# A change to a kernel

A Trainium2 kernel in Tile for eight cores. Each change is traced through the code before it is run; then its result is given, and at the end why.

## The inputs

From the reference program:

~~~python
kernel_name = 'mk_seq_preln_d2_jaxref_r8_10a7f3'
~~~

The reference program's inputs, by name, type and shape, before any split over the cores:

~~~text
L0_attn_x: bfloat16 [4, 512, 256]
L0_attn_Wq: bfloat16 [256, 256]
L0_attn_Wk: bfloat16 [256, 256]
L0_attn_Wv: bfloat16 [256, 256]
L0_attn_Wo: bfloat16 [256, 256]
L0_ffn_W_up: bfloat16 [1024, 256]
L0_ffn_W_gate: bfloat16 [1024, 256]
L0_ffn_W_down: bfloat16 [256, 1024]
L1_attn_w_qkv: bfloat16 [768, 256]
L1_attn_b_qkv: bfloat16 [768]
L1_attn_w_out: bfloat16 [256, 256]
L1_attn_b_out: bfloat16 [256]
L1_ffn_gate_w: bfloat16 [16, 256]
L1_ffn_gate_b: bfloat16 [16]
L1_ffn_w1_shared: bfloat16 [256, 176]
L1_ffn_w2_shared: bfloat16 [176, 256]
L1_ffn_w3_shared: bfloat16 [256, 176]
L1_ffn_w1_routed: bfloat16 [16, 256, 176]
L1_ffn_w2_routed: bfloat16 [16, 176, 256]
L1_ffn_w3_routed: bfloat16 [16, 256, 176]
~~~

## The kernel

This version passes the check below. Parts that the changes do not touch are left out, as marked.

~~~python
import contextlib
import numpy as np
import ml_dtypes
from concourse import mybir, bass
from concourse.libnrt import PhysicalAddress, logical_to_physical_core_id, get_dma_mask_from_physical
AF = mybir.ActivationFunctionType
ALU = mybir.AluOpType
ET = mybir.EngineType
BF = mybir.dt.bfloat16
HF = mybir.dt.float16
F32 = mybir.dt.float32
F32R = mybir.dt.float32r
U16 = mybir.dt.uint16
AX = mybir.AxisListType
ROUND = 192.0
SHIFT = 38.0
REC_LO, REC_HI = 1e-33, 1e32
W18 = 18
VS = 108
LNSET = "natural_log_exp_and_others"
def input_shard_spec():
    return {"L0_attn_x": (("core_a", "core_b"), None, None)}
def _rank(arm, r):
    phys = logical_to_physical_core_id(arm.logical - arm.logical % 8 + r, arm.node_id_4, trn_type="TRN2")
    return PhysicalAddress.from_phys(phys), get_dma_mask_from_physical(arm.pa.phys, phys)
def kernel(tc, ins, outs):
    nc = tc.nc
    G = [list(range(8))]
# ... lines 29 to 43 left out
    with contextlib.ExitStack() as st:
        wp = st.enter_context(tc.sbuf_pool(name="w", bufs=1))
        wk = st.enter_context(tc.sbuf_pool(name="work", bufs=2))
        psum = st.enter_context(tc.psum_pool(name="ps", bufs=1))
        early = contextlib.ExitStack()
        def pst(shape, dt, name, tag, at, bufs):
            return psum.tile(shape, dt, name=name, tag=tag, offset=2048 * at, bufs=bufs)
        ep = early.enter_context(tc.sbuf_pool(name="early", bufs=1))
        x_d = ins["L0_attn_x"]
        xa = ep.tile([128, 4, 256], BF, name="xa")
        xr = x_d[0].rearrange("(j p) d -> p j d", p=128)
        nc.sync.dma_start(out=xa[:, 0:2], in_=xr[:, 0:2])
        cst_s = wp.tile([128, 130], BF, name="cst")
# ... lines 57 to 60 left out
        def load_w(n, eng):
            wq[n] = ep.tile([128, 2, 256], BF, name=n)
            eng.dma_start(out=wq[n][:], in_=ins["L0_attn_" + n].rearrange("(c p) d -> p c d", p=128))
# ... lines 64 to 66 left out
        for n in ("W_up", "W_gate"):
            fw[n] = ep.tile([128, 8, 256], BF, name=n)
# ... lines 69 to 73 left out
        cmask = ep.tile([128, 64], BF, name="cmask")
        nc.sync.dma_start(out=cmask[:], in_=cm_d[bass.ds(sp_par, 1)].squeeze(0))
        fw["W_down"] = ep.tile([128, 2, 1024], BF, name="W_down")
        nc.sync.dma_start(out=fw["W_down"][:], in_=ins["L0_ffn_W_down"].rearrange("(c p) e -> p c e", p=128))
        xo = ep.tile([128, 2, 256], BF, name="xo")
        nc.sync.dma_start(out=xo[:], in_=x_d[0].rearrange("(t i two) d -> i two t d", two=2, i=128)[:, bass.ds(sp_par, 1)].squeeze(1))
        wqkv = wp.tile([128, 6, 256], BF, name="wqkv")
        nc.sync.dma_start(out=wqkv[:], in_=ins["L1_attn_w_qkv"].rearrange("(c p) d -> p c d", p=128))
        wout = wp.tile([128, 2, 256], BF, name="wout")
        nc.sync.dma_start(out=wout[:], in_=ins["L1_attn_w_out"].rearrange("(c p) d -> p c d", p=128))
        bqkv = wp.tile([128, 6], BF, name="bqkv")
        nc.sync.dma_start(out=bqkv[:], in_=ins["L1_attn_b_qkv"].rearrange("(c p) -> p c", p=128))
        bout = wp.tile([1, 256], BF, name="bout")
        nc.sync.dma_start(out=bout[:], in_=ins["L1_attn_b_out"][:].unsqueeze(0))
        gw = wp.tile([16, 256], BF, name="gw")
        nc.sync.dma_start(out=gw[:], in_=ins["L1_ffn_gate_w"][:, :])
        gb = wp.tile([1, 16], BF, name="gb")
        nc.sync.dma_start(out=gb[:], in_=ins["L1_ffn_gate_b"][:].unsqueeze(0))
        raw = {}
        for n in ("w1", "w3"):
            for c in range(2):
                raw[n, c] = wk.tile([128, 16, 176], BF, name="wraw", tag="wraw", bufs=2)
                nc.sync.dma_start(out=raw[n, c][:], in_=ins[f"L1_ffn_{n}_routed"].rearrange("e (c p) h -> c p e h", p=128)[c])
        w2r = wp.tile([128, 22, 256], BF, name="w2r")
        for e in range(16):
            nc.sync.dma_start(out=w2r[8 * e:8 * e + 8], in_=ins["L1_ffn_w2_routed"][e].rearrange("(c i) d -> i c d", i=8))
        w1s = wp.tile([128, 2, 176], BF, name="w1s")
        w3s = wp.tile([128, 2, 176], BF, name="w3s")
        w2s = wp.tile([88, 2, 256], BF, name="w2s")
# ... lines 103 to 105 left out
        zer = ep.tile([128, 512], BF, name="zer")
        nc.vector.memset(zer[:], 0.0)
        eps = wp.tile([128, 1], F32, name="eps")
        nc.vector.memset(eps[:], 1e-5)
        nhalf = wp.tile([128, 2], F32, name="nhalf")
        nc.vector.memset(nhalf[:], -0.5)
        shift = wp.tile([128, 1], F32, name="shift")
        nc.vector.memset(shift[:], -SHIFT)
        nround = wp.tile([128, 1], F32, name="nround")
        nc.vector.memset(nround[:], -ROUND)
        ones_b = wp.tile([128, 128], BF, name="ones_b")
        nc.vector.memset(ones_b[:], 1.0)
        ones_f = ep.tile([128, 128], F32, name="ones_f")
        nc.vector.memset(ones_f[:], 1.0)
        nc.scalar.preload_act_table_set(LNSET)
        identF = wp.tile([128, 128], F32, name="identF")
        hmF = wp.tile([128, 2], F32, name="hmF")
        vz = ep.tile([128, 4, VS * 16], F32R, name="vz")
        for j in range(4):
            nc.gpsimd.memset(vz[:, j].bitcast(F32), 0.0)
            nc.gpsimd.memset(vz[:, j].bitcast(F32).rearrange("p (n w) -> p n w", w=VS)[:, :, 16:17], 1.0)
        identH = wp.tile([128, 128], HF, name="identH")
        nc.gpsimd.tensor_copy(identH[:], ident)
        def rstd(out, var):
            nc.scalar.activation(out, var, AF.Ln, bias=eps[:])
            nc.scalar.activation(out, out, AF.Exp, scale=-0.5)
        def prstd(out, var):
            nc.gpsimd.tensor_scalar(out, var, 1e-5, None, ALU.add)
            nc.gpsimd.tensor_tensor(out, out, nhalf[:, 0:out.shape[1]], ALU.pow)
        def layernorm(x, out, prstd=prstd):
            s6 = wk.tile([128, 6], F32, name="s6", tag="s6", bufs=4)
            mv = wk.tile([128, 2], F32, name="mv", tag="mv", bufs=4)
            rs = wk.tile([128, 1], F32, name="rs", tag="rs", bufs=4)
            nc.vector.bn_stats(s6[:], x)
            nc.vector.bn_aggr(mv[:], s6[:])
            prstd(rs[:], mv[:, 1:2])
            nc.vector.tensor_scalar(out, x, mv[:, 0:1], rs[:], ALU.subtract, ALU.mult)
        xh = ep.tile([128, 2, 512], HF, name="xh")
        xl = ep.tile([128, 2, 512], HF, name="xl")
        kT = ep.tile([128, 2, 512], F32, name="kT")
        q2 = ep.tile([128, 2, 2, 256], F32, name="q2")
        x1 = wp.tile([128, 2, 256], F32, name="x1")
        wT = {n: ep.tile([128, 2, 256], BF, name=n + "T") for n in ("Wq", "Wk", "Wv")}
        woT = ep.tile([128, 2, 256], BF, name="woT")
        wuT = [[wp.tile([128, 2, 512], BF, name=f"wT{i}{h}") for h in range(2)] for i in range(2)]
        wdT = [wp.tile([128, 4, 256], BF, name=f"wdT{h}") for h in range(2)]
        sc = wp.tile([128, 3], F32, name="sc")
        isc = wp.tile([128, 3], F32, name="isc")
        part = wp.tile([128, 3], F32, name="part")
        FN = ("W_up", "W_gate", "W_down")
        def dummy(n, at=0):
            d = pst([128, 512], F32, "warm", f"warm{at}", at, 1)
            for _ in range(n):
                nc.tensor.matmul(d[:, 0:256], lhsT=zer[:, 0:128], rhs=zer[:, 0:256], start=True, stop=True)
        flag = wp.tile([1, 1], mybir.dt.int32, name="flag")
        inr = ep.tile([128, 2, 16], F32, name="inr")
        cnt = ep.tile([128, 1], F32, name="cnt")
        mark = wp.tile([128, 1], F32, name="mark")
        nc.gpsimd.memset(mark[:], 0.0)
        jk = ep.tile([128, 512], BF, name="jk")
        p4 = ep.tile([128, 3, 4], F32, name="p4")
        def absum(i, c, eng=nc.scalar):
            w = fw[FN[i]][:].rearrange("p a b -> p (a b)")[:, 512 * c:512 * c + 512]
            if eng is nc.scalar:
                nc.scalar.activation(jk[:], w, AF.Abs, accum_out=p4[:, i, c:c + 1])
            else:
                nc.vector.tensor_reduce(p4[:, i, c:c + 1], w, axis=AX.X, op=ALU.add, apply_absolute_value=True)
        x2 = wp.tile([128, 2, 256], F32, name="x2")
        hid = wp.tile([128, 2, 8, 128], HF, name="hid")
        def uunit(name):
            return pst([128, 2, 512], F32, name, "U", 0, 2)
        def bank(shape, dt, name):
            return pst(shape, dt, name, "B", 4, 2)
        def acc(i, name, n=256):
            return pst([128, n], F32, name, f"a{i}", 6 + i, 1)
        def ffn_ln(py_, between=None, gaps=()):
            gaps = list(gaps)
            mv = wk.tile([128, 2, 2], F32, name="mvb", tag="mvb")
            rs = [wk.tile([128, 1], F32, name="rsb", tag="rsb") for _ in range(2)]
            xb = wk.tile([128, 2, 256], HF, name="xb", tag="xb")
            for t in range(2):
                nc.vector.tensor_tensor(x1[:, t], py_[t], xo[:, t], ALU.add)
                if gaps:
                    gaps.pop(0)()
                s6 = wk.tile([128, 6], F32, name="s6", tag="s6", bufs=4)
                nc.vector.bn_stats(s6[:], x1[:, t])
                if gaps:
                    gaps.pop(0)()
                nc.vector.bn_aggr(mv[:, t], s6[:])
                rstd(rs[t][:], mv[:, t, 1:2])
            for t in range(2):
                if t == 1 and between:
                    between()
                nc.vector.tensor_scalar(xb[:, t], x1[:, t], mv[:, t, 0:1], rs[t][:], ALU.subtract, ALU.mult)
            nc.scalar.preload_act_table_set("silu_and_others")
            return xb
        def ffn_main(xb, side=None):
            xbT = []
            for t in range(2):
                pt = bank([128, 2, 128], HF, "ptb")
                for k in range(2):
                    nc.tensor.transpose(pt[:, k], xb[:, t, 128 * k:128 * k + 128], identH[:])
                xbT.append(wk.tile([128, 2, 128], HF, name="xbT", tag="xbT"))
                nc.vector.tensor_copy(xbT[t][:], pt[:])
            pdn = [acc(t, f"pdn{t}") for t in range(2)]
            def up(t, e):
                pu = uunit("pu")
                for s in range(2):
                    for i in range(4):
                        for k in range(2):
                            nc.tensor.matmul(pu[:, s, 128 * i:128 * i + 128], lhsT=wuT[s][e // 4][:, k, 128 * i:128 * i + 128],
                                             rhs=xbT[t][:, k], start=k == 0, stop=k == 1)
                su = wk.tile([128, 512], HF, name="su", tag="su")
                nc.scalar.activation(su[:], pu[:, 0], AF.Silu, scale=sc[:, 0:1])
                nc.vector.tensor_tensor(hid[:, t, e:e + 4].rearrange("p a b -> p (a b)"), pu[:, 1], su[:], ALU.mult)
            def down(t):
                for e in range(8):
                    nc.tensor.matmul(pdn[t][:], lhsT=hid[:, t, e], rhs=wdT[e // 4][:, e % 4], start=e == 0, stop=e == 7)
                nc.vector.scalar_tensor_tensor(x2[:, t], pdn[t][:], sgd[:], x1[:, t], ALU.mult, ALU.add)
            side = side or (lambda step: None)
            side(0)
            up(0, 0)
            side(1)
            up(0, 4)
            side(2)
            up(1, 0)
            side(3)
            up(1, 4)
            down(0)
            down(1)
        A1 = wp.tile([128, 2, 256], HF, name="A1")
        B1 = wp.tile([128, 2, 256], HF, name="B1")
        c1 = wp.tile([128, 2], F32, name="c1")
        woutT = wp.tile([128, 2, 256], BF, name="woutT")
        const_b = wp.tile([128, 256], F32, name="const_b")
        gbb = wp.tile([128, 16], F32, name="gbb")
        gwT = wp.tile([128, 2, 16], F32, name="gwT")
        bvb = wp.tile([128, 2, 128], BF, name="bvb")
        def attn1_weights():
            u = uunit("pab")
            for i, (w, r) in enumerate(((0, lambda k: wqkv[:, 2 + k, :]), (4, lambda k: woutT[:, k, :]))):
                for m in range(2):
                    for k in range(2):
                        nc.tensor.matmul(u[:, i, 256 * m:256 * m + 256], lhsT=wqkv[:, w + k, 128 * m:128 * m + 128], rhs=r(k), start=k == 0, stop=k == 1)
            return u
        def attn1_weights2():
            pK = acc(1, "pK", 512)
            for k in range(2):
                nc.tensor.matmul(pK[:, 0:256], lhsT=bvb[:, k], rhs=woutT[:, k, :], start=k == 0, stop=False)
            nc.tensor.matmul(pK[:, 0:256], lhsT=ones_b[0:1], rhs=bout[:], start=False, stop=True)
            nc.tensor.matmul(pK[:, 256:272], lhsT=ones_b[0:1], rhs=gb[:], start=True, stop=True)
            for m in range(2):
                for k in range(2):
                    nc.tensor.matmul(pK[:, 272 + m:273 + m], lhsT=wqkv[:, 2 + k, 128 * m:128 * m + 128], rhs=bqkv[:, k:k + 1], start=k == 0, stop=k == 1)
                nc.tensor.matmul(pK[:, 288 + 16 * m:304 + 16 * m], lhsT=gw[:, 128 * m:128 * m + 128], rhs=ident[0:16, 0:16], start=True, stop=True)
            def evac():
                nc.vector.tensor_copy(const_b[:], pK[:, 0:256])
                nc.vector.tensor_scalar(gbb[:], pK[:, 256:272], 0.5, None, ALU.add)
                nc.vector.tensor_scalar(c1[:], pK[:, 272:274], 1.0 / 16.0, None, ALU.mult)
                nc.vector.tensor_copy(gwT[:], pK[:, 288:320].rearrange("p (m e) -> p m e", m=2))
            return evac
# ... lines 267 to 269 left out
        if True:
            dummy(11)
            def w_transpose(n):
                pt = pst([128, 2, 2, 128], BF, "pt", "wt", 1, 2)
                for c in range(2):
                    for k in range(2):
                        nc.tensor.transpose(pt[:, k, c], wq[n][:, c, 128 * k:128 * k + 128], ident)
                return pt
            def w_evac(n, pt):
                if n == "Wv":
                    for k in range(2):
                        for c in range(2):
                            nc.scalar.copy(wT[n][:, k, 128 * c:128 * c + 128].rearrange("p (a r d) -> p a r d", a=2, r=4),
                                           pt[:, k, c].rearrange("p (r a d) -> p a r d", r=4, a=2))
                elif n == "Wo":
                    nc.scalar.copy(woT[:], pt[:].rearrange("p k c d -> p k (c d)"))
                else:
                    nc.scalar.copy(wT[n][:], pt[:].rearrange("p k c d -> p k (c d)"))
            s6 = ep.tile([128, 4, 6], F32, name="s6a")
            mv = ep.tile([128, 4, 2], F32, name="mva")
            rs = ep.tile([128, 4], F32, name="rsa")
            xns = {}
            def stats(j):
                nc.vector.bn_stats(s6[:, j], xa[:, j])
                nc.vector.bn_aggr(mv[:, j], s6[:, j])
            def rsp(jj):
                sl = slice(2 * jj, 2 * jj + 2)
                rstd(rs[:, sl], mv[:, sl, 1])
            def xnorm(j):
                xn = ep.tile([128, 256], F32, name="xn", tag="xn", bufs=4)
                xns[j] = xn
                nc.vector.tensor_scalar(xn[:], xa[:, j], mv[:, j, 0:1], rs[:, j:j + 1], ALU.subtract, ALU.mult)
            ptx = {}
            def xtrans(j):
                ptx[j] = pst([128, 2, 128], F32, "ptx", f"ptx{j}", (3, 4, 0, 7)[j], 1)
                for k in range(2):
                    nc.tensor.transpose(ptx[j][:, k], xns[j][:, 128 * k:128 * k + 128], identF[:])
                nc.scalar.copy(xh[:, :, 128 * j:128 * j + 128], ptx[j][:])
            def xlow(j):
                js = slice(128 * j, 128 * j + 128)
                nc.vector.tensor_tensor(xl[:, :, js], ptx[j][:], xh[:, :, js], ALU.subtract)
            pks = {}
            def kproj(m, h):
                ms = slice(128 * m, 128 * m + 128)
                hs = slice(256 * h, 256 * h + 256)
                if h == 0:
                    pks[m] = pst([128, 512], F32, "pk", "pk", 5, 3)
                i = 0
                for src in (xh, xl):
                    for k in range(2):
                        nc.tensor.matmul(pks[m][:, hs], lhsT=wT["Wk"][:, k, ms], rhs=src[:, k, hs], start=i == 0, stop=i == 3)
                        i += 1
                if h == 1:
                    nc.scalar.copy(kT[:, m], pks[m][:])
            def qproj(m):
                ms = slice(128 * m, 128 * m + 128)
                pq = pst([128, 512], F32, "pq", "pk", 5, 3)[:, 0:256]
                i = 0
                for src in (xh, xl):
                    for k in range(2):
                        rhs = src[:, k, :].rearrange("p (i two) -> p two i", two=2)[:, bass.ds(pe_par, 1)].squeeze(1)
                        nc.tensor.matmul(pq, lhsT=wT["Wq"][:, k, ms], rhs=rhs, start=i == 0, stop=i == 3)
                        i += 1
                nc.vector.tensor_scalar(q2[:, m, 0], pq, hmF[:, 0:1], None, ALU.mult)
                nc.scalar.activation(q2[:, m, 1], pq, AF.Copy, scale=hmF[:, 1:2])
            def vproj(j):
                pv = pst([128, 512], F32, "pv", "pk", 5, 3)[:, 0:256]
                i = 0
                for src in (xh, xl):
                    for k in range(2):
                        nc.tensor.matmul(pv, lhsT=src[:, k, 128 * j:128 * j + 128], rhs=wT["Wv"][:, k, :], start=i == 0, stop=i == 3)
                        i += 1
                nc.vector.tensor_copy(vz[:, j].rearrange("p (n w) -> p n w", w=VS)[:, :, 0:16], pv.rearrange("p (n d) -> p n d", n=16))
            stats(0)
            stats(1)
            rsp(0)
            nc.vector.tensor_copy(identF[:], ident)
            stats(2)
            stats(3)
            ptk = w_transpose("Wk")
            w_evac("Wk", ptk)
# ... lines 351 to 380 left out
        P = {}
        z = {}
        if True:
            def unit(name):
                return pst([128, 2, 512], F32, name, "S", 0, 3)
            def scores(m, kind):
# ... lines 387 to 389 left out
                if kind == "b2":
# ... lines 391 to 393 left out
                    for u in range(2):
                        p = ep.tile([128, 2, 2, 128], F32R, name="pb2", tag="pb2", bufs=3)
# ... lines 396 to 401 left out
                for u in range(2):
                    p = ep.tile([128, 2, 512], F32R, name="pbig", tag="pbig", bufs=4)
                    P[m, kind, u] = p
                    nc.scalar.activation(p[:], ps[u][:], AF.Exp, bias=shift[:])
            def mask(m, kind, mid=None):
                for u in range(2):
                    if u == 1 and mid:
# ... lines 409 to 418 left out
            def pv(m, kind):
                for rt in range(4):
# ... lines 421 to 425 left out
                    for a, j, lo, rhs in parts:
                        n = 8 * m + 4 * a + rt
                        g, i = n // 6, n % 6
                        M = W18 * (i + 1)
                        out = z[0][0:M, g, lo:256] if g < 2 else z[1][0:M, lo:256]
                        nc.tensor.matmul(out, lhsT=vz[:, j, VS * n - W18 * i:VS * n + W18], rhs=rhs, start=False, stop=False, skip_group_check=True)
            zs = ep.tile([108, 3, 256], F32, name="zs")
            zn = ep.tile([128, 2, 16, 16], F32, name="zn")
            zT = [ep.tile([128, 2, 2, 128], BF, name=f"zT{i}") for i in range(2)]
            den = ep.tile([128, 2, 16], F32, name="den")
            rec = ep.tile([128, 2, 16], F32, name="rec")
# ... lines 437 to 450 left out
            def wot(k):
                pt = unit("ptz")
                for t in range(2):
                    nc.tensor.transpose(pt[:, 0, 128 * t:128 * t + 128], zn[:, t, 8 * k:8 * k + 8].rearrange("p n d -> p (n d)"), identF[:])
                src = pt[:, 0, 0:256].rearrange("p (t q) -> p t q", t=2)
                nc.scalar.copy(zT[0][:, :, k], src)
                nc.vector.tensor_tensor(zT[1][:, :, k], src, zT[0][:, :, k], ALU.subtract)
            def wom(t, k, i, py):
                nc.tensor.matmul(py[:, t], lhsT=zT[i][:, t, k], rhs=woT[:, k], start=False, stop=False, skip_group_check=True)
            def tscale(i):
                pm = unit("pm")[:, 0, 0:4]
                nc.tensor.matmul(pm, lhsT=ones_f[:], rhs=p4[:, i], start=True, stop=True)
                def fin():
                    for op in fin.ops:
                        op()
                fin.ops = [
                    lambda: nc.vector.tensor_reduce(part[:, i:i + 1], pm, axis=AX.X, op=ALU.add),
                    lambda: nc.vector.tensor_scalar(sc[:, i:i + 1], part[:, i:i + 1], 1.0 / 262144.0, 1e-8, ALU.mult, ALU.add),
                    lambda: nc.vector.reciprocal(isc[:, i:i + 1], sc[:, i:i + 1]),
                ]
                return fin
            def quant(i, step):
                w = fw[FN[i]][:].rearrange("p a b -> p (a b)")
                if step == 0:
                    nc.vector.tensor_scalar(w, w, isc[:, i:i + 1], ROUND, ALU.mult, ALU.add)
                else:
                    nc.vector.tensor_scalar(w, w, ROUND - 1.0, ROUND + 1.0, ALU.max, ALU.min)
            def ttrans(i):
# ... lines 479 to 483 left out
                def go(half):
                    for c in range(4):
                        for k in range(2):
                            if i < 2:
                                o = pw[half][:, 512 * k + 128 * c:512 * k + 128 * c + 128]
                                w = fw[FN[i]][:, 4 * half + c, 128 * k:128 * k + 128]
                            else:
                                o = pw[half][:, 256 * c + 128 * k:256 * c + 128 * k + 128]
                                w = fw[FN[i]][:, k, 128 * (4 * half + c):128 * (4 * half + c) + 128]
                            nc.tensor.transpose(o, w, ident)
# ... lines 494 to 496 left out
                def evac(half, act=False):
                    if i < 2:
                        o, v = wuT[i][half][:], pw[half].rearrange("p (k e) -> p k e", k=2)
                    else:
                        o, v = wdT[half][:], pw[half].rearrange("p (c d) -> p c d", c=4)
                    if half == 0 and not act:
                        nc.vector.tensor_scalar(o, v, -ROUND, None, ALU.add)
                    else:
                        nc.scalar.activation(o, v, AF.Identity, bias=nround[:])
# ... lines 506 to 516 left out
            z[1] = pst([128, 256], F32, "zB", "z1", 7, 1)
            nc.tensor.matmul(z[0][:].rearrange("p a b -> p (a b)"), lhsT=zer[:, 0:128], rhs=zer[:], start=True, stop=False, skip_group_check=True)
            nc.tensor.matmul(z[1][:], lhsT=zer[:, 0:128], rhs=zer[:, 0:256], start=True, stop=False, skip_group_check=True)
            pv(0, "b2")
            mask(0, 0)
# ... lines 522 to 526 left out
            scores(1, 0)
            mask(0, 1, lambda: absum(1, 3, nc.vector))
            f0 = tscale(0)
            f1 = tscale(1)
# ... lines 531 to 539 left out
            pv(1, "b2")
            mask(1, 0, lambda: absum(2, 2, nc.vector))
            quant(1, 0)
            quant(1, 1)
            pv(1, 0)
            mask(1, 1, lambda: absum(2, 3, nc.vector))
            ev0 = ttrans(0)
            nc.vector.tensor_copy(zs[0:108, 0:2], z[0][0:108])
            pv(1, 1)
            ev0(1)
            ev0(0, True)
            nc.vector.tensor_copy(zs[0:72, 2:3], z[1][0:72].unsqueeze(1))
            norm((0, 1), 108, 0, 12)
            norm((2,), 72, 12, 16)
            py = pst([128, 2, 256], F32, "pyA", "z0", 6, 1)
            nc.tensor.matmul(py[:].rearrange("p a b -> p (a b)"), lhsT=zer[:, 0:128], rhs=zer[:], start=True, stop=False, skip_group_check=True)
            nc.vector.tensor_copy(bvb[:], bqkv[:, 4:6].unsqueeze(2).to_broadcast([128, 2, 128]))
            ev1, go1 = ttrans(1)
# ... lines 558 to 566 left out
            ev1(1)
            ev1(0, True)
            for k in range(2):
                for i in range(2):
# ... lines 571 to 576 left out
            def count():
                nc.vector.tensor_scalar(inr[:], rec[:], REC_LO, None, ALU.is_ge)
                nc.vector.scalar_tensor_tensor(inr[:], rec[:], REC_HI, inr[:], ALU.is_le, ALU.mult, accum_out=cnt[:])
            xb = ffn_ln([py[:, 0], py[:, 1]], count, f2.ops)
            nc.scalar.copy(A1[:], abp[:, 0].rearrange("p (m d) -> p m d", m=2))
            nc.scalar.copy(B1[:], abp[:, 1].rearrange("p (m d) -> p m d", m=2))
        wpk = {}
        for n in ("w1", "w3"):
            wpk[n] = wp.tile([128, 2, 22, 128], BF, name=n + "p")
# ... lines 586 to 588 left out
        actd = wp.tile([128, 1], F32, name="actd")
        sgd = wp.tile([128, 1], F32, name="sgd")
        okv = []
        def side(step):
            if step == 0:
                pcn = bank([128, 1], F32, "pcn")
                nc.tensor.matmul(pcn[:], lhsT=ones_f[:], rhs=cnt[:], start=True, stop=True)
                nc.vector.tensor_copy(flag[:], pcn[0:1])
                quant(2, 0)
                quant(2, 1)
                nc.vector.tensor_tensor(sgd[:], sc[:, 1:2], sc[:, 2:3], ALU.mult)
            elif step == 2:
                ev = ttrans(2)
                ev(0)
                ev(1)
                evk()
            elif step == 3:
                okv.append(nc.values_load(flag[0:1, 0:1], min_val=0, max_val=4096))
        ffn_main(xb, side)
        man.close()
        ok = okv[0]
        with tc.If(ok < 4096, preferred_fallthrough_block=True):
            with tc.sbuf_pool(name="exact", bufs=2) as xq:
                nc.gpsimd.memset(mark[:], 1.0)
                fmask = xq.tile([128, 2, 512], BF, name="fmask", bufs=1)
                nc.sync.dma_start(out=fmask[:], in_=fm_d[bass.ds(sp_par, 1)].squeeze(0))
                for h in range(16):
                    m, rt, a = h // 8, h % 8 // 2, h % 2
                    n = 8 * m + 4 * a + rt
                    rs_ = slice(32 * rt, 32 * rt + 32)
                    for t in range(2):
                        ps = bank([128, 512], F32, "fs")
                        nc.tensor.matmul(ps[:], lhsT=q2[rs_, m, a, 128 * t:128 * t + 128], rhs=kT[rs_, m], start=True, stop=True)
                        s_ = xq.tile([128, 512], F32, name="fsm", tag="fsm")
                        nc.vector.tensor_tensor(s_[:], ps[:], fmask[:, t], ALU.add)
                        mx_ = xq.tile([128, 1], F32, name="fmx", tag="fmx")
                        nc.vector.tensor_reduce(mx_[:], s_[:], axis=AX.X, op=ALU.max, negate=True)
                        dn_ = xq.tile([128, 1], F32, name="fdn", tag="fdn")
                        nc.scalar.activation(s_[:], s_[:], AF.Exp, bias=mx_[:], accum_out=dn_[:])
                        nc.vector.reciprocal(dn_[:], dn_[:])
                        pt_ = bank([128, 4, 128], F32, "fpt")
                        for j in range(4):
                            nc.tensor.transpose(pt_[:, j], s_[:, 128 * j:128 * j + 128], identF[:])
                        pT_ = xq.tile([128, 4, 128], F32R, name="fpT", tag="fpT", bufs=1)
                        nc.vector.tensor_copy(pT_[:], pt_[:])
                        pz_ = bank([128, 16], F32, "fz")
                        for j in range(4):
                            nc.tensor.matmul(pz_[:], lhsT=pT_[:, j], rhs=vz[:, j, VS * n:VS * n + 16], start=j == 0, stop=j == 3)
                        nc.vector.tensor_scalar(zn[:, t, h], pz_[:], dn_[:], None, ALU.mult)
                for k in range(2):
                    wot(k)
                pyx = [acc(t, f"pyx{t}") for t in range(2)]
                for t in range(2):
                    for k in range(2):
                        for i in range(2):
                            nc.tensor.matmul(pyx[t][:], lhsT=zT[i][:, t, k], rhs=woT[:, k], start=k + i == 0, stop=k + i == 2)
                ffn_main(ffn_ln([pyx[0][:], pyx[1][:]]))
        early.close()
        lp = st.enter_context(tc.sbuf_pool(name="latesb", bufs=2, reuse_waits="tile"))
        xc = wp.tile([128, 2, 256], HF, name="xc")
        xp = wp.tile([128, 2, 256], HF, name="xp")
        kcT = wp.tile([128, 2, 4, 128], HF, name="kcT")
        qa = wp.tile([128, 2, 256], HF, name="qa")
        xB = wp.tile([128, 4, 256], HF, name="xB")
        x3 = wp.tile([128, 2, 256], F32, name="x3")
        x2c = wp.tile([128, 2, 256], F32, name="x2c")
        xdT = wp.tile([128, 2, 2, 128], BF, name="xdT")
        xdF = wp.tile([128, 2, 2, 128], F32, name="xdF")
        P8 = wp.tile([128, 2, 128], BF, name="P8")
        res = wp.tile([128, 2, 256], BF, name="res")
        every = [lp.tile([128, 8, 256], BF, name=f"every{t}", bufs=1) for t in range(2)]
        def tcopy(src, o):
            for t in range(2):
                pt = bank([128, 2, 128], HF, "ptc")
                for k in range(2):
                    nc.tensor.transpose(pt[:, k], src[:, t, 128 * k:128 * k + 128], identH[:])
                nc.vector.tensor_copy(kcT[:, :, o + t], pt[:])
        def values(o, evac=nc.scalar.copy):
            pv_ = acc(o // 2, "pvx", 512)
            for t in range(2):
                for k in range(2):
                    nc.tensor.matmul(pv_[:, 256 * t:256 * t + 256], lhsT=kcT[:, k, o + t], rhs=B1[:, k], start=k == 0, stop=k == 1)
            return lambda: evac(xB[:, o:o + 2].rearrange("p a b -> p (a b)"), pv_[:])
        psc = [None, None]
        def scores1(t, o):
            for k in range(2):
                nc.tensor.matmul(psc[t][:, 128 * o:128 * o + 256], lhsT=qa[:, k, 128 * t:128 * t + 128],
                                 rhs=kcT[:, k, o:o + 2].rearrange("p a b -> p (a b)"), start=k == 0, stop=k == 1)
        def ln2(x, out):
            mv = [wk.tile([128, 2], F32, name="mv", tag="mv", bufs=4) for _ in range(2)]
            rs = [wk.tile([128, 1], F32, name="rs", tag="rs", bufs=4) for _ in range(2)]
            def stats(t, rstd=rstd):
                s6 = wk.tile([128, 6], F32, name="s6", tag="s6", bufs=4)
                nc.vector.bn_stats(s6[:], x[:, t])
                nc.vector.bn_aggr(mv[t][:], s6[:])
                rstd(rs[t][:], mv[t][:, 1:2])
            def norm_(t):
                nc.vector.tensor_scalar(out(t), x[:, t], mv[t][:, 0:1], rs[t][:], ALU.subtract, ALU.mult)
            return stats, norm_
        prs, rdens, prTs = [], [], []
        def softmax1(t):
            mx = wk.tile([128, 1], F32, name="mx", tag="mx")
            nc.vector.tensor_reduce(mx[:], psc[t], axis=AX.X, op=ALU.max, negate=True)
            dn = wk.tile([128, 1], F32, name="dn", tag="dn")
            pr = lp.tile([128, 4, 128], HF, name="pr", tag="pr")
            nc.scalar.activation(pr[:].rearrange("p a b -> p (a b)"), psc[t], AF.Exp, bias=mx[:], accum_out=dn[:])
            prs.append(pr)
            rdens.append(dn)
        def prtrans(t):
            pt = bank([128, 4, 128], HF, "ptp")
            for j in range(4):
                nc.tensor.transpose(pt[:, j], prs[t][:, j], identH[:])
            prT = lp.tile([128, 4, 128], HF, name="prT", tag="prT")
            nc.vector.tensor_copy(prT[:], pt[:])
            prTs.append(prT)
        def attn_out(t):
            po = bank([128, 256], F32, "po")
            for j in range(4):
                nc.tensor.matmul(po[:], lhsT=prTs[t][:, j], rhs=xB[:, j], start=j == 0, stop=j == 3)
            rden = wk.tile([128, 1], F32, name="rden", tag="rden")
            nc.vector.reciprocal(rden[:], rdens[t][:])
            nc.vector.scalar_tensor_tensor(x3[:, t], po[:], rden[:], x2c[:, t], ALU.mult, ALU.add)
        xds = [lp.tile([128, 256], F32, name="xd", tag="xd") for _ in range(2)]
        def moe_trans(t):
            pt = bank([128, 2, 128], F32, "ptd")
            for k in range(2):
                nc.tensor.transpose(pt[:, k], xds[t][:, 128 * k:128 * k + 128], identF[:])
            nc.scalar.copy(xdT[:, t], pt[:])
            return lambda: nc.vector.tensor_copy(xdF[:, t], pt[:])
        ths = []
        def router_a(t):
            pl = bank([128, 16], F32, "pl")
            for k in range(2):
                nc.tensor.matmul(pl[:], lhsT=xdF[:, t, k], rhs=gwT[:, k], start=k == 0, stop=k == 1)
            th = wk.tile([128, 16], F32, name="th", tag="th")
            nc.scalar.activation(th[:], pl[:], AF.Tanh, scale=0.5)
            ths.append(th)
        s24s = []
        for t in range(2):
            s24 = wk.tile([128, 24], F32, name="s24", tag="s24")
            nc.gpsimd.memset(s24[:], -1e30)
            s24s.append(s24)
        def router_b(t):
            th, s24 = ths[t], s24s[t]
            t8 = wk.tile([128, 8], F32, name="t8", tag="t8")
            sm4 = wk.tile([128, 1], F32, name="sm4", tag="sm4")
            rep = wk.tile([128, 24], F32, name="rep", tag="rep")
            rs4 = wk.tile([128, 1], F32, name="rs4", tag="rs4")
            pb = wk.tile([128, 16, 8], BF, name="pb", tag="pb")
            def ptrans():
                ptp = bank([128, 128], BF, "ptpp")
                nc.tensor.transpose(ptp[:], pb[:].rearrange("p a b -> p (a b)"), ident)
                nc.vector.tensor_copy(P8[:, t], ptp[:])
            return [
                lambda: nc.vector.scalar_tensor_tensor(s24[:, 0:16], th[:], 0.5, gbb[:], ALU.mult, ALU.add),
                lambda: nc.vector.max(t8[:], s24[:, 0:16]),
                lambda: (nc.vector.tensor_reduce(sm4[:], t8[:, 0:4], axis=AX.X, op=ALU.add), nc.vector.memset(t8[:, 4:8], -1e30)),
                lambda: (nc.vector.match_replace(rep[:], t8[:], s24[:], 0.0), nc.vector.reciprocal(rs4[:], sm4[:])),
                lambda: nc.vector.tensor_tensor(rep[:, 0:16], s24[:, 0:16], rep[:, 0:16], ALU.subtract),
                lambda: nc.vector.tensor_scalar(pb[:], rep[:, 0:16].unsqueeze(2).to_broadcast([128, 16, 8]), rs4[:], None, ALU.mult),
                ptrans,
            ]
        pyo = {}
        class Unit:
            def __init__(self, t, cs, first=False, last=False):
                self.t, self.cs, self.n, self.opens, self.last = t, cs, len(cs), first, last
            def fill(self):
                self.u = u = uunit("pe")
                if not self.cs:
                    for s, w in enumerate((w1s, w3s)):
                        for i in range(2):
                            for k in range(2):
                                nc.tensor.matmul(u[0:88, s, 128 * i:128 * i + 128], lhsT=w[:, k, 88 * i:88 * i + 88], rhs=xdT[:, self.t, k], start=k == 0, stop=k == 1)
                    return
                for s, w in enumerate(("w1", "w3")):
                    for i, c in enumerate(self.cs):
                        for k in range(2):
                            nc.tensor.matmul(u[:, s, 128 * i:128 * i + 128], lhsT=wpk[w][:, k, c], rhs=xdT[:, self.t, k], start=k == 0, stop=k == 1)
            def first(self):
                self.h1 = lp.tile([128, 512], BF, name="h1", tag="h1s", bufs=4)
                if not self.cs:
                    nc.scalar.activation(self.h1[0:88, 0:256], self.u[0:88, 0, 0:256], AF.Silu)
                else:
                    nc.scalar.copy(self.h1[:, 0:128 * self.n], self.u[:, 0, 0:128 * self.n])
            def prod(self):
                self.zz = lp.tile([128, 512], BF, name="zz", tag="zz", bufs=4)
                p, w = (88, 256) if not self.cs else (128, 128 * self.n)
                nc.vector.tensor_tensor(self.zz[0:p, 0:w], self.u[0:p, 1, 0:w], self.h1[0:p, 0:w], ALU.mult)
            def silu(self):
                if self.cs:
                    self.sz = lp.tile([128, 4, 128], BF, name="sz", tag="sz", bufs=4)
                    nc.scalar.activation(self.sz[:, 0:self.n].rearrange("p a b -> p (a b)"), self.zz[:, 0:128 * self.n], AF.Silu)
            def weigh(self):
                if self.cs:
                    self.h3 = lp.tile([128, 4, 128], BF, name="h3", tag="h3", bufs=4)
                    nc.vector.tensor_tensor(self.h3[:, 0:self.n], self.sz[:, 0:self.n], P8[:, self.t].unsqueeze(1).to_broadcast([128, self.n, 128]), ALU.mult)
            def down(self):
                t = self.t
                if self.opens:
                    pyo[t] = acc(t, f"pyo{t}")
                if self.cs:
                    ops = [(self.h3[:, i], w2r[:, c]) for i, c in enumerate(self.cs)]
                else:
                    ops = [(self.zz[0:88, 128 * i:128 * i + 128], w2s[:, i]) for i in range(2)]
                for i, (l, r) in enumerate(ops):
                    nc.tensor.matmul(pyo[t][:], lhsT=l, rhs=r, start=self.opens and i == 0, stop=self.last and i == len(ops) - 1)
                if self.last:
                    nc.vector.tensor_tensor(res[:, t], pyo[t][:], x3[:, t], ALU.add)
        units = [Unit(0, [], first=True)]
        units += [Unit(0, list(range(c, min(c + 4, 22))), last=c + 4 >= 22) for c in range(0, 22, 4)]
        units += [Unit(1, list(range(c, min(c + 4, 22))), first=c == 0) for c in range(0, 22, 4)]
        units.append(Unit(1, [], last=True))
        def warm(n, i=1):
            d = acc(i, "warm", 512)
            for _ in range(n):
                nc.tensor.matmul(d[:, 0:256], lhsT=identH[:], rhs=A1[:, 0], start=True, stop=True)
        man2 = contextlib.ExitStack()
        man2.enter_context(tc.manual_schedule(engines={ET.Activation, ET.PE, ET.DVE, ET.Pool}))
        if True:
            nc.scalar.copy(actd[:], mark[:])
            nc.scalar.preload_act_table_set(LNSET)
            stats, norm_ = ln2(x2, lambda t: xc[:, t])
            stats(0)
            stats(1)
            norm_(0)
            norm_(1)
            for t in range(2):
                nc.gpsimd.tensor_tensor(x2c[:, t], x2[:, t], const_b[:], ALU.add)
            with tc.collective(replica_groups=G, shared_outs=[xp[:]], sems=1, stream="pair") as cc:
                for arm in tc.SwitchCoreId([ET.Pool], n=256):
                    pa, mask_ = _rank(arm, (arm.logical % 8) ^ 1)
                    cc.remote_dma(xp[:], xc[:], remote_sem=cc.sems[0], local_sem=None, pid=pa.pnc, routing_id=pa.rid, dma_engine_mask=mask_)
                cc.wait_inc(cc.sems[0], 16, acquire=[xp[:]])
            for t in range(2):
                nc.gpsimd.memset(every[t][:], 0.0)
            tcopy(xc, 0)
            warm(3)
            for m in range(2):
                pq = uunit("pqa")[:, 0, 0:256]
                for k in range(2):
                    nc.tensor.matmul(pq, lhsT=A1[:, k, 128 * m:128 * m + 128], rhs=kcT[:, k, 0:2].rearrange("p a b -> p (a b)"), start=k == 0, stop=k == 1)
                nc.scalar.activation(qa[:, m], pq, AF.Identity, bias=c1[:, m:m + 1], scale=1.0 / 16.0)
            warm(3)
            tcopy(xp, 2)
            psc[:] = [uunit("psc")[:, 0], uunit("psc")[:, 0]]
            warm(1)
            for t in range(2):
# ... lines 836 to 840 left out
            ev0()
            stats, norm_ = ln2(x3, lambda t: xds[t][:])
            prtrans(0)
            values(2)()
            prtrans(1)
            attn_out(0)
            stats(0)
            attn_out(1)
            norm_(0)
            stats(1, prstd)
            warm(12, 0)
            ev = moe_trans(0)
# ... lines 853 to 858 left out
            ev = moe_trans(1)
            r0, r1 = router_b(0), None
            for _ in range(3):
                r0.pop(0)()
            ev()
            r0.pop(0)()
            N = len(units)
            for k in range(N + 3):
# ... lines 867 to 884 left out
                if k >= 3:
                    units[k - 3].down()
        man2.close()
        for t in range(2):
            with tc.collective(replica_groups=G, shared_outs=[every[t][:]], sems=1, stream=f"gather{t}") as cc:
                for arm in tc.SwitchCoreId([ET.Pool], n=256):
                    r = arm.logical % 8
                    pa, mask = _rank(arm, 0)
                    eng = [e for e in range(16) if mask >> e & 1][:8]
                    cc.remote_dma(every[t][:, r], res[:, t], remote_sem=cc.sems[0], local_sem=None, pid=pa.pnc, routing_id=pa.rid,
                                  dma_engine_mask=sum(1 << e for e in eng))
                    if r == 0:
# ... lines 897 to 900 left out
~~~

## The check

Each version is built for the chip and then run in the instruction-level simulator with its race detector on. The run must end, and the outputs must be finite and agree with the reference within bounds. A version can fail by a data race, a semaphore race, a deadlock, NaN or inf, wrong values, a read of memory that it has not written, or a refusal by the build. The simulator fills memory that was never written with NaN and refuses most reads of bytes that still belong to an earlier tile. Tile gives a tile its slot at its first write; tiles of one tag take their slots in the order in which the code first writes them, while other ready work may be reordered; a deadlock over slots is found when the kernel is built.

## Change 1, to the kernel above

~~~diff
--- before.py
+++ after.py
@@ -199,7 +199,11 @@
                 nc.vector.tensor_scalar(xb[:, t], x1[:, t], mv[:, t, 0:1], rs[t][:], ALU.subtract, ALU.mult)
             nc.scalar.preload_act_table_set("silu_and_others")
             return xb
-        def ffn_main(xb, side=None):
+        def ffn_down(pdn, t):
+            for e in range(8):
+                nc.tensor.matmul(pdn[:], lhsT=hid[:, t, e], rhs=wdT[e // 4][:, e % 4], start=e == 0, stop=e == 7)
+            nc.vector.scalar_tensor_tensor(x2[:, t], pdn[:], sgd[:], x1[:, t], ALU.mult, ALU.add)
+        def ffn_main(xb, side):
             xbT = []
             for t in range(2):
                 pt = bank([128, 2, 128], HF, "ptb")
@@ -218,11 +222,6 @@
                 su = wk.tile([128, 512], HF, name="su", tag="su")
                 nc.scalar.activation(su[:], pu[:, 0], AF.Silu, scale=sc[:, 0:1])
                 nc.vector.tensor_tensor(hid[:, t, e:e + 4].rearrange("p a b -> p (a b)"), pu[:, 1], su[:], ALU.mult)
-            def down(t):
-                for e in range(8):
-                    nc.tensor.matmul(pdn[t][:], lhsT=hid[:, t, e], rhs=wdT[e // 4][:, e % 4], start=e == 0, stop=e == 7)
-                nc.vector.scalar_tensor_tensor(x2[:, t], pdn[t][:], sgd[:], x1[:, t], ALU.mult, ALU.add)
-            side = side or (lambda step: None)
             side(0)
             up(0, 0)
             side(1)
@@ -231,8 +230,8 @@
             up(1, 0)
             side(3)
             up(1, 4)
-            down(0)
-            down(1)
+            for t in range(2):
+                ffn_down(pdn[t], t)
         A1 = wp.tile([128, 2, 256], HF, name="A1")
         B1 = wp.tile([128, 2, 256], HF, name="B1")
         c1 = wp.tile([128, 2], F32, name="c1")
@@ -612,15 +611,20 @@
                 nc.gpsimd.memset(mark[:], 1.0)
                 fmask = xq.tile([128, 2, 512], BF, name="fmask", bufs=1)
                 nc.sync.dma_start(out=fmask[:], in_=fm_d[bass.ds(sp_par, 1)].squeeze(0))
-                for h in range(16):
-                    m, rt, a = h // 8, h % 8 // 2, h % 2
-                    n = 8 * m + 4 * a + rt
-                    rs_ = slice(32 * rt, 32 * rt + 32)
-                    for t in range(2):
+                q2v = q2[:].rearrange("p m a (t q) -> p (m a t) q", t=2)
+                vzv = vz[:].rearrange("p j (g r w) -> p j g r w", r=4, w=VS)
+                znv = zn[:].rearrange("p t (m r a) d -> p t m r a d", m=2, a=2)
+                with tc.For_i(0, 8) as g:
+                    qs = xq.tile([128, 128], F32, name="fq", tag="fq")
+                    nc.vector.tensor_copy(qs[:], q2v[:, bass.ds(g, 1)].squeeze(1))
+                    ks = xq.tile([128, 512], F32, name="fk", tag="fk")
+                    nc.vector.tensor_copy(ks[:], kT[:, bass.ds(g // 4, 1)].squeeze(1))
+                    for rt in range(4):
+                        rs_ = slice(32 * rt, 32 * rt + 32)
                         ps = bank([128, 512], F32, "fs")
-                        nc.tensor.matmul(ps[:], lhsT=q2[rs_, m, a, 128 * t:128 * t + 128], rhs=kT[rs_, m], start=True, stop=True)
+                        nc.tensor.matmul(ps[:], lhsT=qs[rs_], rhs=ks[rs_], start=True, stop=True)
                         s_ = xq.tile([128, 512], F32, name="fsm", tag="fsm")
-                        nc.vector.tensor_tensor(s_[:], ps[:], fmask[:, t], ALU.add)
+                        nc.vector.tensor_tensor(s_[:], ps[:], fmask[:, bass.ds(g % 2, 1)].squeeze(1), ALU.add)
                         mx_ = xq.tile([128, 1], F32, name="fmx", tag="fmx")
                         nc.vector.tensor_reduce(mx_[:], s_[:], axis=AX.X, op=ALU.max, negate=True)
                         dn_ = xq.tile([128, 1], F32, name="fdn", tag="fdn")
@@ -633,8 +637,9 @@
                         nc.vector.tensor_copy(pT_[:], pt_[:])
                         pz_ = bank([128, 16], F32, "fz")
                         for j in range(4):
-                            nc.tensor.matmul(pz_[:], lhsT=pT_[:, j], rhs=vz[:, j, VS * n:VS * n + 16], start=j == 0, stop=j == 3)
-                        nc.vector.tensor_scalar(zn[:, t, h], pz_[:], dn_[:], None, ALU.mult)
+                            nc.tensor.matmul(pz_[:], lhsT=pT_[:, j], rhs=vzv[:, j, bass.ds(g // 2, 1), rt, 0:16].squeeze(1), start=j == 0, stop=j == 3)
+                        o = znv[:, bass.ds(g % 2, 1), bass.ds(g // 4, 1), rt, bass.ds(g // 2 % 2, 1)].squeeze(1).squeeze(1).squeeze(1)
+                        nc.vector.tensor_scalar(o, pz_[:], dn_[:], None, ALU.mult)
                 for k in range(2):
                     wot(k)
                 pyx = [acc(t, f"pyx{t}") for t in range(2)]
@@ -642,7 +647,28 @@
                     for k in range(2):
                         for i in range(2):
                             nc.tensor.matmul(pyx[t][:], lhsT=zT[i][:, t, k], rhs=woT[:, k], start=k + i == 0, stop=k + i == 2)
-                ffn_main(ffn_ln([pyx[0][:], pyx[1][:]]))
+                xb = ffn_ln([pyx[0][:], pyx[1][:]])
+                xT = xq.tile([128, 2, 2, 128], HF, name="fxT", bufs=1)
+                for t in range(2):
+                    pt = bank([128, 2, 128], HF, "ptb")
+                    for k in range(2):
+                        nc.tensor.transpose(pt[:, k], xb[:, t, 128 * k:128 * k + 128], identH[:])
+                    nc.vector.tensor_copy(xT[:, :, t], pt[:])
+                for e in range(0, 8, 2):
+                    pu = uunit("pu")
+                    for w in range(2):
+                        for i in range(2):
+                            c = 128 * ((e + i) % 4)
+                            for k in range(2):
+                                nc.tensor.matmul(pu[:, w, 256 * i:256 * i + 256], lhsT=wuT[w][e // 4][:, k, c:c + 128],
+                                                 rhs=xT[:, k].rearrange("p t q -> p (t q)"), start=k == 0, stop=k == 1)
+                    su = wk.tile([128, 512], HF, name="su", tag="su")
+                    nc.scalar.activation(su[:], pu[:, 0], AF.Silu, scale=sc[:, 0:1])
+                    nc.vector.tensor_tensor(hid[:, :, e:e + 2].rearrange("p t i q -> p i t q"), pu[:, 1].rearrange("p (i t q) -> p i t q", i=2, t=2),
+                                            su[:].rearrange("p (i t q) -> p i t q", i=2, t=2), ALU.mult)
+                pdn = [acc(t, f"pdn{t}") for t in range(2)]
+                for t in range(2):
+                    ffn_down(pdn[t], t)
         early.close()
         lp = st.enter_context(tc.sbuf_pool(name="latesb", bufs=2, reuse_waits="tile"))
         xc = wp.tile([128, 2, 256], HF, name="xc")
~~~

### Trace

1. The hunks in order.
 - Hunk 1: the closure `down` leaves `ffn_main` and becomes `ffn_down(pdn, t)`; `side` loses its default.
 - Hunks 2 and 3: `down` and the fallback for `side` go; the tail calls `ffn_down(pdn[t], t)` for t = 0, 1.
 - Hunk 4: inside `tc.If`, 16 heads × 2 query tiles become `tc.For_i(0, 8) as g` around `range(4)`. New tags are `fq` [128,128] F32 and `fk` [128,512] F32; new views are `q2v`, `vzv`, `znv`.
 - Hunk 5: `vz` and `zn` are indexed by expressions of g.
 - Hunk 6: the branch's `ffn_main(ffn_ln(...))` becomes an inlined form with `fxT`, four `pu` units and late `pdn` accumulators.

2. Does the first FFN still do the same work? The old matmul was `lhsT=hid[:, t, e], rhs=wdT[e // 4][:, e % 4]`, with start at e = 0 and stop at e = 7, then x2 from `sgd` and `x1`. The new function has those same expressions. `pdn` is now one tile, and `pdn[:]` has the [128,256] shape of old `pdn[t][:]`. `sgd` is assigned before `ffn_main(xb, side)` runs and is written at side step 0. The only remaining caller passes `side`.

3. Which head does g name? `q2` is [128, m, a, 256], and "p (m a t) q" has strides 512, 256, 128, so it merges to stride 128.
 - g = 0 is m0 a0 t0; g = 5 is m1 a0 t1; g = 7 is m1 a1 t1.
 - `kT[:, bass.ds(g // 4, 1)]` gives m = 0, 1, 1 for those trips.
 - `fmask[:, bass.ds(g % 2, 1)]` gives t = 0, 1, 1.
 - Each squeeze removes the size-1 dim, leaving [128,128] for `qs` and [128,512] for `ks` and the mask.
 All maxima are in range: q2v 7 of 8, kT 1 of 2, fmask 1 of 2.

4. Is the value block right? Old n = 8m + 4a + rt = 4(2m+a) + rt, and 2m + a = g // 2. `vzv` has 16 blocks split as 4 by r = 4, so block (g // 2, rt) is n. For g = 5, rt = 3: n = 11 both ways. The slice [128,1,16] squeezes to [128,16], columns VS·n to VS·n+16, matching `rhs` before.

5. Is the destination right? Old h satisfies m = h//8, rt = h%8//2, a = h%2, so h = 8m + 2rt + a. `znv` splits 16 as (m r a), strides 8, 2, 1 in heads. For g = 7, rt = 3: h = 15, t = 1. For g = 2, rt = 0: m0, a1, h = 1, t = 0. The three `squeeze(1)` calls remove t, m and a in turn (rt is an integer index) and leave [128,16] for `pz_`. All 32 pairs are written once across 8 × 4 trips, so `wot` sees a full `zn`.

6. Are dynamic operands legal on these engines? The DVE sees them on `q2v`, `kT`, `fmask` and the `zn` output; PE on the `vz` moving operand. A register offset on a matmul's moving operand already occurs in `qproj` with `bass.ds(pe_par, 1)`. Each is a free-dim offset; partitions remain dim 0, the form the Trainium skill requires on its SBUF page. Alignment holds, since every step is a multiple of whole elements.

7. PSUM in the loop: one rt allocates `fs`, `fpt`, `fz` from tag B with two slots, 12 allocations a trip. Write order is fs, fpt, fz, and each one's reader precedes the need for its slot two allocations later: `fz` needs `fs` freed, which the mask add does; the next `fs` needs `fpt` freed, which the `pT_` copy does. No cycle. Between trips the default back edge drains and synchronises every engine, so slot reuse over it is ordered.

8. Can the For_i stand inside the If, with its barrier? If one engine skipped the branch the barrier could stall. `nc.values_load(flag...)` names no engine subset, and the branch's work already spans PE, ACT, DVE, Pool and SP. All decide from the same flag, so they enter or skip together. Whether the builder restricts such nesting cannot be read from the printed lines.

9. Is the branch taken? `count` marks each `rec` between REC_LO and REC_HI: 2·16 per partition, ×128 = 4096. With ordinary normalised inputs the flag would be 4096 and the branch is skipped; then only building matters for hunks 4 to 6. The arithmetic is followed anyway.

10. Hunk 6 indexes. `fxT` is [k, t, q]; `xT[:, :, t]` takes [128,2,128] from `pt`. rhs `xT[:, k]` is 256 columns in (t q) order. For e = 0, c = 0, 128 from half 0; e = 2, c = 256, 384; e = 6, c = 256, 384 from half 1. `pu[:, w, 256*i...]` stays within bank w. Does the second i's `start=True` spoil the first? It clears written bits, not data, and the first group is already finished, so its values remain. The product writes `hid[:, :, e:e+2]` as p i t q, three free dims; pu and su are in (i t q). The Trainium skill gives tensor_tensor three 3-D patterns with partitions carried separately, so the output fits. One PSUM input only, and a 16-bit output in SBUF.

11. `pdn` shares tags a0/a1 with `pyx`. `ffn_ln` reads `pyx` into `x1` before any `pdn` write, so the slots come free. `hid` is complete over e = 0, 2, 4, 6 before `ffn_down`. `sc` and `sgd` exist from the main path. `x1` and `x2` are overwritten as before.

12. Space: new bytes per partition are fq 2·512 + fk 2·2048 + fxT 1024 = 6144. Visible sums: early about 101,000; w about 67,900 by this point plus 15,900 declared after `early.close()`; work about 17,500; old exact about 8,300. Counting everything as live at once gives about 216,700 against about 212,800. With the late `xc`…`res` placed only at their first write, it is about 200,900. Tile gives a slot at first write, and those writes follow `early.close()`, so the smaller figure appears to apply. Left-out declarations keep the total from being exact; this remains the main risk.

13. Weighing: the indices all agree, banks and slots have readers that free them, and the branch's dataflow is unchanged. The riskiest new access is the three-index `znv` write, closed by h = 8m + 2rt + a. A build refusal over space or nesting is the leading alternative. The forecast is a pass.

Verdict before the run: it passes the check (chance of passing: 70 in 100).

### Result

The version was refused by the build.

~~~text
ValueError: Not enough space for pool "exact" with 14.125 kb per partition, max_allocated=0 in MemoryType.SB. There was 9.40625 kb per partition left
Pool allocated at kernel.py:610
~~~

## Trying a fix

The message says that pool `exact` needs 14.125 kb per partition and that 9.40625 kb is left. Its tags add up to that demand: `fmask` 2, `fq` 2 × 0.5, `fk` 2 × 2, `fsm` 2 × 2, `fmx` and `fdn` 0.125 together, `fpT` 2, `fxT` 1. Before the change the sum was 8.125; the new `fq`, `fk` and `fxT` lines add 6. Step 12 saw the risk but settled on its smaller total; the shortage of 4.71875 kb is near its all-live one. A repair must remove at least that much. One slot for `fk` and one for `fsm` save 4, and `fxT`, first written after the last `fpT` is read, can take the `fpT` slot and save 1. The loop and the inlined FFN stay, and no tile outside this pool is touched.

~~~diff
--- before.py
+++ after.py
@@ -618,5 +618,5 @@
                     qs = xq.tile([128, 128], F32, name="fq", tag="fq")
                     nc.vector.tensor_copy(qs[:], q2v[:, bass.ds(g, 1)].squeeze(1))
-                    ks = xq.tile([128, 512], F32, name="fk", tag="fk")
+                    ks = xq.tile([128, 512], F32, name="fk", tag="fk", bufs=1)
                     nc.vector.tensor_copy(ks[:], kT[:, bass.ds(g // 4, 1)].squeeze(1))
                     for rt in range(4):
@@ -624,5 +624,5 @@
                         ps = bank([128, 512], F32, "fs")
                         nc.tensor.matmul(ps[:], lhsT=qs[rs_], rhs=ks[rs_], start=True, stop=True)
-                        s_ = xq.tile([128, 512], F32, name="fsm", tag="fsm")
+                        s_ = xq.tile([128, 512], F32, name="fsm", tag="fsm", bufs=1)
                         nc.vector.tensor_tensor(s_[:], ps[:], fmask[:, bass.ds(g % 2, 1)].squeeze(1), ALU.add)
                         mx_ = xq.tile([128, 1], F32, name="fmx", tag="fmx")
@@ -649,5 +649,5 @@
                             nc.tensor.matmul(pyx[t][:], lhsT=zT[i][:, t, k], rhs=woT[:, k], start=k + i == 0, stop=k + i == 2)
                 xb = ffn_ln([pyx[0][:], pyx[1][:]])
-                xT = xq.tile([128, 2, 2, 128], HF, name="fxT", bufs=1)
+                xT = xq.tile([128, 2, 2, 128], HF, name="fxT", tag="fpT", bufs=1)
                 for t in range(2):
                     pt = bank([128, 2, 128], HF, "ptb")
~~~

The pool now needs 2 + 1 + 2 + 2 + 0.125 + 2 = 9.125 kb, which leaves 0.28125 kb. Single slots add waits but no cycle: the next `s_` waits for four transposes into `pt_`, whose slot the earlier mask add frees, and `ks` is read only within its trip. `fxT` follows every `fpz` operand read. The remaining risk is a second refusal hidden so far, over the dynamic slices or the loop inside `tc.If`. Chance of passing: 77 in 100.

The patched version passed the check.

The run confirms that the build places `exact` and that the check passes; the patched version was not run on a chip. The patch cures the shortage and gives up the second slots of `fk` and `fsm`. Within a trip a new `s_` now waits for the last use of the old; `ks` is allocated once a trip, and the back edge already orders it. No run tested one edit alone. Whether the run took the branch is not printed; if the flag was 4096 the branch was skipped, and its loop and inlined FFN were built but their values were not tested. In the forecast, "whose slot the earlier mask add frees" is false: the `zn` write frees `pt_`'s slot, and "`fpz`" should read `fz`.

## Why change 1 failed

A pool whose tags have no `offset=`, such as `exact`, is placed as one block of its full size, the sum over its tags of `bufs` slots each; that rule comes from the message, whose demand this sum reproduces. `fq` and `fk` count twice because the pool is opened with `bufs=2`. Before the change, the branch's tiles took 8320 bytes, 1312 fewer than the space left.

On a chip. The build refuses this version, so no program exists and nothing reaches a chip.

The trace in hindsight. Step 12 is the false one. Its added 6144 bytes are right, and it formed two totals: about 216,700 with everything live, over the limit of about 212,800, and about 200,900 without `xc` to `res`. It chose the smaller because "Tile gives a slot at first write", carrying the rule for a tile's slot over to a pool's reserved size, unchecked.

The arithmetic was in reach. Early, w and work at 101,000 + 67,900 + 17,500 leave about 26,600 bytes, far above what the message leaves. Taking off the late w tiles, 15,872 bytes, leaves about 10,700, close to it. So the w pool was likely reserved with its late tiles, and the step's discarded total, about 3,900 over, was near the true 4832. Its remark that left-out declarations keep the sum inexact pointed to a larger total, not a smaller one.

The index steps 3 to 5 recount correctly, and the patched version keeps those views. The trace named no second fault, and the run showed none.

To carry over. When a change adds tiles to a pool opened beside full ones, multiply each new tag by its `bufs` (the pool's, unless the tile call gives its own) and add the outer pools at full size, including tiles the code declares later; a first-write rule for slots does not shrink a pool.
